# A change to a kernel

A Trainium2 kernel in raw Bass. Each change is traced through the code before it is run; then its result is given, and at the end why.

## The inputs

From the reference program:

~~~python
kernel_name = 'mk_xattn_ffn_d1_seqx_r4_4b1ec3'
~~~

The reference program's inputs, by name, type and shape:

~~~text
x: float32 [4, 512, 512]
ctx_512: float32 [4, 512, 128]
L0_xattn_Wq: float32 [128, 128]
L0_xattn_Wk: float32 [128, 128]
L0_xattn_gamma_raw: float32 []
L0_ffn_gate_w: float32 [8, 512]
L0_ffn_w1: float32 [8, 512, 352]
L0_ffn_w3: float32 [8, 512, 352]
L0_ffn_w2: float32 [8, 352, 512]
L0_ffn_sw1: float32 [512, 704]
L0_ffn_sw3: float32 [512, 704]
L0_ffn_sw2: float32 [704, 512]
~~~

## The kernel

This version passes the check below. Parts that the changes do not touch are left out, as marked.

~~~python
from contextlib import ExitStack
import concourse.bass as bass
from concourse import mybir
ALU = mybir.AluOpType
ACT = mybir.ActivationFunctionType
F32 = mybir.dt.float32
BF16 = mybir.dt.bfloat16
F16 = mybir.dt.float16
I32 = mybir.dt.int32
AX = mybir.AxisListType
RMAX = bass.bass_isa.ReduceOp.max
RADD = bass.bass_isa.ReduceOp.add
P = 128
B, N, DM = 4, 512, 512
DC = 128
HEADS, DH = 4, 32
TOPK_KEEP = int(N * 0.3)
NT = N // P
KC = DM // P
TT = B * NT
E, FI = 8, 352
FS = 2 * FI
SC = -(-FS // P)
FC = -(-FI // P)
SLOTS = 2
PAIRS = TT * P * SLOTS
ET = (PAIRS + E * (P - 1)) // P
HALVINGS = 12
BITS = 24
RANKS = 8
LN_EPS = 1e-5
SIM_SCALE = 1.0 / (float(DH) ** 0.5 * HEADS)
def landed(j, par):
    return 8 * (j + 2 - par)
def chunk_rows(width, c):
    return min(P, width - c * P)
def build(nc, x, ctxt, wq, wk, gamma, gate_w, w1, w3, w2, sw1, sw3, sw2, out, z_dram, res_dram, y_dram):
    with ExitStack() as stack:
        def sb(name, shape, dt=F32):
            return stack.enter_context(nc.sbuf_tensor(name, shape, dt))
        def sem(name):
            return stack.enter_context(nc.semaphore(name))
# ... lines 43 to 46 left out
        w13_in = w13_sb[:].rearrange("p (g k i) -> p g k i", g=2 * E + 1, k=KC)
# ... lines 48 to 51 left out
        def over_w2(at, width):
            return w2_sb[:, at:at + width]
        x1 = [over_w2(i * NT * DM, NT * DM).rearrange("p (t n) -> p t n", t=NT) for i in range(2)]
# ... lines 55 to 58 left out
        def in_room(at, width):
            return room[:, at:at + width]
        S = in_room(0, NT * N).rearrange("p (t n) -> p t n", t=NT)
        A = in_room(NT * N, NT * N).rearrange("p (t n) -> p t n", t=NT)
# ... lines 63 to 86 left out
        ssil = over_w2(4 * NT * DM + SC * N, N)
        junk = sb("junk", [P, 2, N], mybir.dt.uint8)
        gam = sb("gam", [P, 4])
        pows = sb("pows", [P, BITS + 1])
        wtab = sb("wtab", [P, BITS + 1])
        big = sb("big", [P, 1])
        tD = sb("tD", [P, NT])
        cnt = sb("cnt", [P, NT])
        okc = sb("okc", [P, NT])
        thr = sb("thr", [P, NT])
        top8 = sb("top8", [P, NT, RANKS])
        oh8 = sb("oh8", [P, NT, RANKS])
        missed = sb("missed", [P, 2])
        redo = sb("redo", [1, 1], I32)
        st1 = sb("st1", [P, NT, 6])
        mv1 = sb("mv1", [P, NT, 2])
        mv2 = sb("mv2", [P, NT, 2])
        sc1 = sb("sc1", [P, 3, NT])
        sc2 = sb("sc2", [P, 3, NT])
        mhalf = sb("mhalf", [P, NT])
        lg = sb("lg", [P, TT, E])
        ps = stack.enter_context(nc.psum_tensor("ps", [P, 8, 512], F32))
        def bank(i):
            return ps[:, i, :]
        sems = {}
        def sm(name):
            if name not in sems:
                sems[name] = sem(name)
            return sems[name]
# ... lines 116 to 138 left out
        INV_T = 2
        HG0 = 4
        EZ, EH, EHT, EY = 0, 1, 5, 6
        def store_res(sp, b):
            sp.wait_ge(sm("y_added"), NT * (b + 1))
            sp.dma_start(res_dram[b * N:(b + 1) * N].rearrange("(t p) n -> p t n", p=P), x1[b % 2]).then_inc(sm("res_out"), 16)
        @block.sync
        def _(sp):
            sp.dma_start(wqk[:, 0, :], wq[:]).then_inc(sm("wq_in"), 16)
            sp.dma_start(wqk[:, 1, :], wk[:]).then_inc(sm("wq_in"), 16)
            sp.dma_start(gw_in, gate_w[:]).then_inc(sm("wq_in"), 16)
            sp.dma_start(gam[:, 0:1], gamma[:].broadcast_to([P, 1])).then_inc(sm("gamma_in"), 16)
            def load_batch(b):
                if b == 0:
                    sp.dma_start(c_in, ctxt[b].rearrange("(t p) d -> p t d", p=P)).then_inc(sm(f"ctx_in{b % 2}"), 16)
                if b >= 2:
                    sp.wait_ge(sm("res_out"), 16 * (b - 1))
                sp.dma_start(x1[b % 2], x[b].rearrange("(t p) n -> p t n", p=P)).then_inc(sm(f"x_in{b % 2}"), 16)
            load_batch(0)
            sp.dma_start(sw13_in[:, 0], sw1.rearrange("(k p) i -> p k i", p=P)).then_inc(sm("sw13_in"), 16)
# ... lines 159 to 165 left out
            sp.wait_ge(sm("sw_high"), 2)
            for g in range(2 * E):
                src = (w1, w3)[g // E][g % E]
                sp.dma_start(w13_in[:, g + 1], src.rearrange("(k p) i -> p k i", p=P)).then_inc(sm(f"w13_in{g % 4}"), 16)
            for b in range(B):
                sp.wait_ge(sm("z_done"), NT * (b + 1))
                sp.dma_start(z_dram[b * N:(b + 1) * N].rearrange("(t p) n -> p t n", p=P), z).then_inc(sm("z_out"), 16)
                if b >= 1:
                    store_res(sp, b - 1)
# ... lines 175 to 177 left out
            sp.wait_ge(sm("res_out"), 16 * B)
            sp.wait_ge(sm("z_out"), 16 * B)
            sp.wait_ge(sm("tokid_made"), 1)
            fullf = FI // P
# ... lines 182 to 184 left out
            def store_y(j, par):
                sp.wait_ge(sm("y_done"), j + 1)
                sp.dma_start(y_dram[bass.ds(j, 1)].rearrange("a p n -> (a p) n"), ysb[par]).then_inc(sm(f"y_out{par}"), 16)
            for j in range(5):
                store_y(j, j % 2)
# ... lines 190 to 201 left out
        def _(gp):
            made = [0]
            def const(ins):
                ins.then_inc(consts, 1)
                made[0] += 1
                gp.wait_ge(consts, made[0])
            const(gp.memset(ones, 1.0))
            const(gp.memset(mhalf[:], -0.5))
            const(gp.memset(half[:], 0.5))
            for i in range(BITS + 1):
                const(gp.memset(pows[:, i:i + 1], 2.0 ** -i))
            const(gp.affine_select(out=ident[:], in_=ones, compare_op=ALU.is_equal, fill=0.0, base=0,
                                   pattern=[[-1, P]], channel_multiplier=1))
            gp.sem_inc(sm("ident_made"), 1)
            const(gp.affine_select(out=tri, in_=ones, compare_op=ALU.is_gt, fill=0.0, base=0,
                                   pattern=[[1, P]], channel_multiplier=-1))
            const(gp.iota(iota_q, pattern=[[1, P]], base=0, channel_multiplier=0, allow_small_or_imprecise_dtypes=True))
# ... lines 219 to 221 left out
            gp.sem_inc(sm("consts_made"), 1)
            step = sm("pool_step")
            steps = [0]
            def link(ins):
                ins.then_inc(step, 1)
                steps[0] += 1
                gp.wait_ge(step, steps[0])
            def norm(which):
                gp.wait_ge(sm("squares_summed"), which + 1)
                link(gp.partition_all_reduce(wnorm[:, which, 1:2], wnorm[:, which, 0:1], P, RADD))
                gp.tensor_tensor(wnorm[:, which, 2:3], wnorm[:, which, 1:2], half[:], ALU.pow).then_inc(sm("wnorm_made"), 1)
            def blend(b):
                gp.wait_ge(sm("stats1"), NT * (b + 1))
                gp.wait_ge(sm("gamma_made"), 1)
                link(gp.tensor_scalar(sc1[:, 0, :], mv1[:, :, 1], LN_EPS, None, ALU.add))
                link(gp.tensor_tensor(sc1[:, 1, :], sc1[:, 0, :], mhalf[:], ALU.pow))
                link(gp.tensor_scalar(sc1[:, 0, :], sc1[:, 1, :], gam[:, 2:3], None, ALU.mult))
                link(gp.tensor_tensor(sc1[:, 1, :], sc1[:, 0, :], mv1[:, :, 0], ALU.mult))
                link(gp.tensor_scalar(sc1[:, 2, :], sc1[:, 1, :], -1.0, None, ALU.mult))
                link(gp.tensor_scalar(sc1[:, 0, :], sc1[:, 0, :], 1.0, None, ALU.add))
                for t in range(NT):
                    gp.tensor_scalar(x1[b % 2][:, t, :], x1[b % 2][:, t, :], sc1[:, 0, t:t + 1], sc1[:, 2, t:t + 1],
                                     ALU.mult, ALU.add).then_inc(sm("blended"), 1)
            def normed(b):
                gp.wait_ge(sm("stats2"), NT * (b + 1))
                link(gp.tensor_scalar(sc2[:, 0, :], mv2[:, :, 1], LN_EPS, None, ALU.add))
                link(gp.tensor_tensor(sc2[:, 1, :], sc2[:, 0, :], mhalf[:], ALU.pow))
                link(gp.tensor_tensor(sc2[:, 0, :], sc2[:, 1, :], mv2[:, :, 0], ALU.mult))
                link(gp.tensor_scalar(sc2[:, 2, :], sc2[:, 0, :], -1.0, None, ALU.mult))
                for t in range(NT):
                    gp.tensor_scalar(z[:, t, :], x1[b % 2][:, t, :], sc2[:, 1, t:t + 1], sc2[:, 2, t:t + 1],
                                     ALU.mult, ALU.add).then_inc(sm("z_done"), 1)
            def find_missed(b):
                gp.wait_ge(sm("missed_set"), b + 1)
                gp.partition_all_reduce(missed[:, 1:2], missed[:, 0:1], P, RMAX).then_inc(sm("missed_any"), 1)
            for b in range(B):
                blend(b)
                if b == 0:
                    norm(0)
                find_missed(b)
                normed(b)
                if b == 1:
                    norm(1)
            gp.wait_ge(sm("z_out"), 16 * B)
            gp.wait_ge(sm("tokid_made"), 1)
            gp.wait_ge(sm("attn_idle"), 1)
            def gather(j, par, first):
                if not first:
                    gp.wait_ge(sm(f"gathered{par}"), landed(j - 2, par))
                    gp.sem_inc(sm("pool_pass"), 1)
                gp.tensor_copy(gidx[par][:], tokid[:, bass.ds(j, 1)]).then_inc(sm("gidx_made"), 1)
                if not first:
                    gp.wait_ge(sm("zg_turned"), j - 1)
                    gp.sem_inc(sm("pool_pass"), 1)
                gp.wait_ge(sm("gidx_made"), j + 1)
                gp.sem_inc(sm("pool_pass"), 1)
                gp.indirect_dma_start(out=zg[par], out_offset=None, in_=z_dram[:],
                                      in_offset=bass.IndirectOffsetOnAxis(ap=gidx[par][:], axis=0)).then_inc(sm(f"gathered{par}"), 16)
            for j in range(3):
                gather(j, j % 2, j < 2)
# ... lines 282 to 287 left out
            for t in range(TT):
                for s, row in ((0, row0), (1, row1)):
                    gp.indirect_dma_start(out=row[:, t, :], out_offset=None, in_=y_dram.rearrange("j p n -> (j p) n"),
                                          in_offset=bass.IndirectOffsetOnAxis(ap=posi[:, s, t:t + 1], axis=0)).then_inc(sm(f"rows_in{t}"), 16)
        ACT_TILES = {True: 2, False: 2}
        def split_tiles(b):
            n = ACT_TILES[b == 0]
            return list(range(NT - n)), list(range(NT - n, NT))
        AT_STEP = [3, 3, 3, 3]
        STEPS = SC + NT
        def squares_at(b, s):
            n = 2 * (b * STEPS + s - 5)
            return [g for g in (n, n + 1) if 0 <= g < 2 * E]
        def split_at(b, s):
            g = b * STEPS + s - STEPS - 7
            return [g] if 0 <= g < 2 * E else []
        def halving_range(s):
            return range(sum(AT_STEP[:s]), sum(AT_STEP[:s + 1])) if s < len(AT_STEP) else []
        def counted(b, i):
            before = sum(len(split_tiles(c)[1]) for c in range(b)) * HALVINGS
            return before + (i + 1) * len(split_tiles(b)[1])
        @block.scalar
        def _(act):
            act.wait_ge(sm("gamma_in"), 16)
            act.activation(gam[:, 1:2], gam[:, 0:1], ACT.Tanh, scale=0.5).then_inc(sm("gamma_tanh"), 1)
            act.wait_ge(sm("w_psum"), 1)
            act.copy(wT[:], ps[:, 0, 0:2 * DC].rearrange("p (a d) -> p a d", a=2)).then_inc(sm("w_ev"), 1)
            act.copy(gwT[:], ps[:, 1, 0:KC * E].rearrange("p (k e) -> p k e", e=E)).then_inc(sm("w_ev"), 1)
            def project(b):
                act.wait_ge(sm("ctx_turned"), b + 1)
                if b:
                    act.wait_ge(sm("qk_made"), 2 * b)
                act.copy(cT, bank(0)).then_inc(sm("cT_done"), 1)
                act.wait_ge(sm("qk_made"), 2 * b + 1)
                if b:
                    act.wait_ge(sm("sim_made"), NT * b)
                act.copy(qT, bank(1)).then_inc(sm("qk_done"), 1)
                act.wait_ge(sm("qk_made"), 2 * b + 2)
                act.copy(kT, bank(2)).then_inc(sm("qk_done"), 1)
                for t in range(NT):
                    act.wait_ge(sm("sim_made"), NT * b + t + 1)
                    if b:
                        act.wait_ge(sm("masked"), NT * b)
                    act.activation(S[:, t, :], bank((t + 3) % 4), ACT.Identity, scale=SIM_SCALE).then_inc(sm("sim_done"), 1)
                if b + 1 < B:
                    act.dma_start(c_in, ctxt[b + 1].rearrange("(t p) d -> p t d", p=P)).then_inc(sm(f"ctx_in{(b + 1) % 2}"), 16)
            def lift(b):
                act.wait_ge(sm("tA_set"), HALVINGS * b + 1)
                if b:
                    act.wait_ge(sm("z_out"), 16 * b)
                    act.wait_ge(sm("z_turned"), KC * b)
                for t in range(NT):
                    act.activation(A[:, t, :], S[:, t, :], ACT.Identity, bias=wtab[:, 0:1]).then_inc(sm("lifted"), 1)
            def tanh(b):
                for t in range(NT):
                    act.wait_ge(sm("top_done"), NT * b + t + 1)
                    act.activation(A[:, t, :], S[:, t, :], ACT.Tanh, scale=0.5).then_inc(sm("tanh_done"), 1)
            def count(b, i):
                act.wait_ge(sm("tA_set"), HALVINGS * b + i + 1)
                for t in split_tiles(b)[1]:
                    act.activation(bank(t), S[:, t, :], ACT.Sign, bias=tD[:, t:t + 1], scale=-1.0,
                                   accum_out=cnt[:, t:t + 1]).then_inc(sm("counted"), 1)
            def turn_z(b):
                for k in range(KC):
                    act.wait_ge(sm("z_turned"), KC * b + k + 1)
                    if b >= 2:
                        act.wait_ge(sm("s_up"), SC * (b - 1))
                    act.copy(zT[b % 2][:, 0, k, :], bank(k)).then_inc(sm("zT_high"), 1)
            def square_shared():
                act.wait_ge(sm("sw13_in"), 32)
                for a in range(2):
                    act.activation(w13_sb[:, (2 + a) * KC * FS:(3 + a) * KC * FS], w13_sb[:, a * KC * FS:(a + 1) * KC * FS], ACT.Square,
                                   accum_out=wsq[:, a:a + 1]).then_inc(sm("squared"), 1)
                act.activation(w13_sb[:, 4 * KC * FS:4 * KC * FS + KC * E], gwT[:].rearrange("p k e -> p (k e)"), ACT.Square,
                               accum_out=wsq[:, 2:3]).then_inc(sm("squared"), 1)
            def square_expert(g):
                act.wait_ge(sm(f"w13_in{g % 4}"), 16 * (g // 4 + 1))
                if g:
                    act.wait_ge(sm("squared"), 3 + g)
                act.activation(w13_in[:, 0], w13_in[:, g + 1], ACT.Square, accum_out=wsq[:, 3 + g:4 + g]).then_inc(sm("squared"), 1)
            def high_shared():
                act.wait_ge(sm("scaled"), 1)
                for a in range(2):
                    act.activation(sw13_v[:, a, :, 0, :], sw13_in[:, a], ACT.Identity, scale=scl[:, 0, 0:1]).then_inc(sm("sw_high"), 1)
                act.activation(gw16[:, :, 0, :], gwT[:], ACT.Identity, scale=scl[:, 0, 0:1]).then_inc(sm("sw_high"), 1)
            def high_expert(g):
                act.wait_ge(sm("scaled"), 2)
                if g:
                    act.wait_ge(sm("w_low"), g)
                act.activation(w13_v[:, g, :, 0, :], w13_in[:, g + 1], ACT.Identity, scale=scl[:, 1, 0:1]).then_inc(sm("w_high"), 1)
            def silu(b, c):
                m = chunk_rows(FS, c)
                g = SC * b + c
                act.wait_ge(sm("s_up"), g + 1)
                if g >= 1:
                    act.wait_ge(sm("hg_done"), g)
                act.activation(ssil[0:m], bank(HG0 + 2 * (c % 2))[0:m], ACT.Silu, scale=scl[0:m, 0, 1:2]).then_inc(sm("silu_done"), 1)
            project(0)
            for i in range(HALVINGS):
                count(0, i)
                if i == 0:
                    lift(0)
                if i == HALVINGS // 2:
                    square_shared()
            high_shared()
            tanh(0)
            turn_z(0)
            for b in range(B):
                if b + 1 < B:
                    project(b + 1)
                for s in range(SC + NT):
# ... lines 399 to 404 left out
                    if b + 1 < B:
                        for i in halving_range(s):
                            count(b + 1, i)
                            if i == 0:
                                lift(b + 1)
                        if s == 5:
                            tanh(b + 1)
                    elif s == 0:
# ... lines 413 to 416 left out
            def silu_e(j, par):
                act.wait_ge(sm("e_up"), j + 1)
                act.activation(esil[par], bank(EH + 2 * par)[:, 0:FI], ACT.Silu, scale=scl[:, 1, 1:2]).then_inc(sm("e_silu"), 1)
            def zg_ev(j, par):
                act.wait_ge(sm("zg_turned"), j + 1)
                act.copy(zgT[par][:, 0], bank(EZ).rearrange("p (k n) -> p k n", k=KC)).then_inc(sm("zgT_high"), 1)
            def hgT_ev(j, par):
                act.wait_ge(sm("e_hturned"), j + 1)
                act.copy(hgT[par][:, 0:FC - 1, :], bank(EHT)[:, 0:(FC - 1) * P].rearrange("p (c n) -> p c n", n=P)).then_inc(sm("hgT_done"), 1)
                last = chunk_rows(FI, FC - 1)
                act.copy(hgT[par][0:last, FC - 1, :], bank(EHT)[0:last, (FC - 1) * P:FC * P]).then_inc(sm("hgT_done"), 1)
            def e_step(s, par, lo=True):
                if not isinstance(s, int) or s < ET:
                    if not isinstance(s, int) or s >= 2:
# ... lines 431 to 449 left out
        def _(dve):
            step = sm("dve_step")
            steps = [0]
            def link(ins):
                ins.then_inc(step, 1)
                steps[0] += 1
                dve.wait_ge(step, steps[0])
            def follow(ins):
                ins.then_inc(step, 1)
                steps[0] += 1
            def settle():
                dve.wait_ge(step, steps[0])
            dve.wait_ge(sm("gamma_tanh"), 1)
            link(dve.tensor_scalar(gam[:, 2:3], gam[:, 1:2], -0.5, 0.5, ALU.mult, ALU.add))
            dve.tensor_scalar(gam[:, 3:4], gam[:, 1:2], 0.125, 0.125, ALU.mult, ALU.add).then_inc(sm("gamma_made"), 1)
            def stats1(b):
                dve.wait_ge(sm(f"x_in{b % 2}"), 16 * (b // 2 + 1))
                for t in range(NT):
                    link(dve.bn_stats(st1[:, t, :], x1[b % 2][:, t, :]))
                    dve.bn_aggr(mv1[:, t, :], st1[:, t, :]).then_inc(sm("stats1"), 1)
            def open_range(b):
                dve.wait_ge(sm("sim_done"), NT * (b + 1))
                dve.wait_ge(sm("consts_made"), 1)
                link(dve.tensor_reduce(big[:], S, AX.XY, ALU.max, apply_absolute_value=True))
                link(dve.tensor_scalar(big[:].bitcast(I32), big[:].bitcast(I32), 0x7F800000, None, ALU.bitwise_and))
                link(dve.tensor_scalar(wtab[:], pows[:], big[:, 0:1], 2.0, ALU.mult, ALU.mult))
                dve.memset(tD[:], 0.0).then_inc(sm("t_zero"), 1)
                dve.wait_ge(sm("t_zero"), b + 1)
                dve.sem_inc(sm("tA_set"), 1)
            def halve(b, i):
                dt, at = split_tiles(b)
                for t in dt:
                    follow(dve.tensor_scalar(junk[:, t, :], S[:, t, :], tD[:, t:t + 1], None, ALU.is_ge, ALU.add,
                                             accum_out=cnt[:, t:t + 1]))
                settle()
                d = slice(dt[0], dt[-1] + 1)
                a = slice(at[0], at[-1] + 1)
                link(dve.tensor_scalar(okc[:, d], cnt[:, d], float(TOPK_KEEP), -0.5, ALU.is_ge, ALU.add))
                link(dve.scalar_tensor_tensor(tD[:, d], okc[:, d], wtab[:, i:i + 1], tD[:, d], ALU.mult, ALU.add))
                dve.wait_ge(sm("counted"), counted(b, i))
                link(dve.tensor_scalar(okc[:, a], cnt[:, a], float(N - 2 * TOPK_KEEP), -0.5, ALU.is_le, ALU.add))
                ins = dve.scalar_tensor_tensor(tD[:, a], okc[:, a], wtab[:, i:i + 1], tD[:, a], ALU.mult, ALU.add)
                if i + 1 < HALVINGS:
                    ins.then_inc(sm("tA_set"), 1)
                else:
                    link(ins)
            def pick(b):
                link(dve.tensor_scalar(thr[:], tD[:], wtab[:, HALVINGS:HALVINGS + 1], None, ALU.add))
                for t in range(NT):
                    follow(dve.tensor_scalar(bank(t), S[:, t, :], thr[:, t:t + 1], None, ALU.is_lt, ALU.add,
                                             accum_out=cnt[:, t:t + 1]))
                settle()
                for t in range(NT):
                    dve.wait_ge(sm("lifted"), NT * b + t + 1)
                    follow(dve.tensor_tensor(A[:, t, :], bank(t), A[:, t, :], ALU.mult))
                settle()
                for t in range(NT):
                    dve.max(top8[:, t, :], A[:, t, :]).then_inc(sm("top_done"), 1)
                link(dve.tensor_scalar(okc[:], cnt[:], float(TOPK_KEEP - N - 1), None, ALU.add))
                link(dve.tensor_tensor(oh8[:], iota_e[:].unsqueeze(1).broadcast_to([P, NT, RANKS]),
                                       okc[:].unsqueeze(2).broadcast_to([P, NT, RANKS]), ALU.is_equal))
                link(dve.tensor_reduce(missed[:, 0:1], oh8[:], AX.XY, ALU.add))
                dve.tensor_scalar(missed[:, 0:1], missed[:, 0:1], float(NT), None, ALU.is_lt).then_inc(sm("missed_set"), 1)
                dve.wait_ge(sm("top_done"), NT * (b + 1))
                link(dve.tensor_tensor(oh8[:], oh8[:], top8[:], ALU.mult))
                link(dve.tensor_reduce(thr[:], oh8[:], AX.X, ALU.add))
                link(dve.tensor_scalar(thr[:], thr[:], wtab[:, 0:1], wtab[:, BITS:BITS + 1], ALU.subtract, ALU.subtract))
                dve.wait_ge(sm("missed_any"), b + 1)
                link(dve.tensor_copy(redo[:], missed[0:1, 1:2]))
                any_missed = dve.value_load(redo[0:1, 0:1], min_val=0, max_val=1)
                per = NT + 2
                base = (per * (BITS - HALVINGS) + 1) * b
                with dve.If(any_missed > 0):
                    with dve.Fori(HALVINGS, BITS) as i:
                        for t in range(NT):
                            dve.tensor_scalar(bank(t), S[:, t, :], tD[:, t:t + 1], None, ALU.is_ge, ALU.add,
                                              accum_out=cnt[:, t:t + 1]).then_inc(sm("redone"), 1)
                        dve.wait_ge(sm("redone"), base + NT + (i - HALVINGS) * per)
                        dve.tensor_scalar(okc[:], cnt[:], float(TOPK_KEEP), -0.5, ALU.is_ge, ALU.add).then_inc(sm("redone"), 1)
                        dve.wait_ge(sm("redone"), base + NT + 1 + (i - HALVINGS) * per)
                        dve.scalar_tensor_tensor(tD[:], okc[:], wtab[:, bass.ds(i, 1)], tD[:], ALU.mult, ALU.add).then_inc(sm("redone"), 1)
                        dve.wait_ge(sm("redone"), base + NT + 2 + (i - HALVINGS) * per)
                        dve.sem_inc(sm("dve_pass"), 1)
                    dve.tensor_scalar(thr[:], tD[:], wtab[:, BITS:BITS + 1], None, ALU.subtract).then_inc(sm("redone"), 1)
                    dve.wait_ge(sm("redone"), base + per * (BITS - HALVINGS) + 1)
                    dve.sem_inc(sm("dve_pass"), 1)
                with dve.Else():
                    dve.sem_inc(sm("redone"), per * (BITS - HALVINGS) + 1)
            def mask(b):
                for t in range(NT):
                    follow(dve.tensor_scalar(bank(t), S[:, t, :], thr[:, t:t + 1], None, ALU.is_ge))
                settle()
                for t in range(NT):
                    dve.wait_ge(sm("tanh_done"), NT * b + t + 1)
                    dve.scalar_tensor_tensor(A[:, t, :], A[:, t, :], 1.0, bank(t), ALU.add, ALU.mult).then_inc(sm("masked"), 1)
                dve.wait_ge(sm("masked"), NT * (b + 1))
                for t in range(NT):
                    dve.wait_ge(sm("blended"), NT * b + t + 1)
                    follow(dve.scalar_tensor_tensor(x1[b % 2][:, t, :], A[:, t, :], gam[:, 3:4], x1[b % 2][:, t, :], ALU.mult, ALU.add))
                settle()
            def join(b):
                for t in range(NT):
                    dve.wait_ge(sm("a_turned"), NT * b + t + 1)
                    dve.scalar_tensor_tensor(x1[b % 2][:, t, :], bank(t), gam[:, 3:4], x1[b % 2][:, t, :], ALU.mult, ALU.add).then_inc(sm("joined"), 1)
                for t in range(NT):
                    dve.wait_ge(sm("joined"), NT * b + t + 1)
                    link(dve.bn_stats(st1[:, t, :], x1[b % 2][:, t, :]))
                    dve.bn_aggr(mv2[:, t, :], st1[:, t, :]).then_inc(sm("stats2"), 1)
            def sum_squares(which):
                parts = wsq[:, 3:3 + 2 * E] if which else wsq[:, 0:3]
                dve.wait_ge(sm("squared"), (0, 3)[which] + parts.shape[1])
                dve.tensor_reduce(wnorm[:, which, 0:1], parts, AX.X, ALU.add).then_inc(sm("squares_summed"), 1)
            def scale(which):
                top = wnorm[:, which, 2:3]
                to, back = scl[:, which, 0:1], scl[:, which, 1:2]
                dve.wait_ge(sm("wnorm_made"), which + 1)
                link(dve.tensor_scalar(top.bitcast(I32), top.bitcast(I32), 0x7F800000, None, ALU.bitwise_and))
                link(dve.tensor_scalar(top, top, 2.0 ** -60, None, ALU.max))
                link(dve.reciprocal(to, top))
                link(dve.tensor_scalar(back, top, 2.0 ** -14, None, ALU.mult))
                dve.tensor_scalar(to, to, 2.0 ** 14, None, ALU.mult).then_inc(sm("scaled"), 1)
                dve.wait_ge(sm("scaled"), which + 1)
            def low_shared():
                for a in range(2):
                    dve.wait_ge(sm("sw_high"), a + 1)
                    dve.scalar_tensor_tensor(sw13_v[:, a, :, 1, :], sw13_in[:, a], scl[:, 0, 0:1], sw13_v[:, a, :, 0, :],
                                             ALU.mult, ALU.subtract).then_inc(sm("sw_low"), 1)
                dve.wait_ge(sm("sw_high"), 3)
                dve.scalar_tensor_tensor(gw16[:, :, 1, :], gwT[:], scl[:, 0, 0:1], gw16[:, :, 0, :],
                                         ALU.mult, ALU.subtract).then_inc(sm("sw_low"), 1)
            def low_expert(g):
                dve.wait_ge(sm("w_high"), g + 1)
                dve.scalar_tensor_tensor(w13_v[:, g, :, 1, :], w13_in[:, g + 1], scl[:, 1, 0:1], w13_v[:, g, :, 0, :],
                                         ALU.mult, ALU.subtract).then_inc(sm("w_low"), 1)
            def low_z(b):
                for k in range(KC):
                    dve.wait_ge(sm("zT_high"), KC * b + k + 1)
                    dve.tensor_tensor(zT[b % 2][:, 1, k, :], bank(k), zT[b % 2][:, 0, k, :], ALU.subtract).then_inc(sm("zT_done"), 1)
            def logits(b):
                dve.wait_ge(sm("lg_made"), b + 1)
                dve.tensor_scalar(lg[:, b * NT:(b + 1) * NT, :], bank(0)[:, 0:NT * E].rearrange("p (t e) -> p t e", e=E),
                                  scl[:, 0, 1:2], None, ALU.mult).then_inc(sm("lg_done"), 1)
            def hidden(b, c):
                m = chunk_rows(FS, c)
                dve.wait_ge(sm("silu_done"), SC * b + c + 1)
                if b:
                    dve.wait_ge(sm("s_down"), NT * b)
                dve.scalar_tensor_tensor(hgs[0:m, c, :], bank(HG0 + 2 * (c % 2) + 1)[0:m], scl[0:m, 0, 1:2], ssil[0:m],
                                         ALU.mult, ALU.mult).then_inc(sm("hg_done"), 1)
            def add_y(b, t):
                dve.wait_ge(sm("s_down"), NT * b + t + 1)
                dve.wait_ge(sm("z_done"), NT * (b + 1))
                dve.tensor_tensor(x1[b % 2][:, t, :], bank(HG0 + t), x1[b % 2][:, t, :], ALU.add).then_inc(sm("y_added"), 1)
            def v(i):
                return rt[:, i, :].rearrange("p (t e) -> p t e", e=E)
            def over_e(ap):
                return ap.unsqueeze(2).broadcast_to([P, TT, E])
            def over_t(ap, n=TT):
                return ap.unsqueeze(1).broadcast_to([P, n, E])
            W0, W1, POS0, POS1, Q0, J0 = 0, 1, 2, 3, 4, 6
            def route_a():
                dve.wait_ge(sm("lg_done"), B)
                link(dve.tensor_reduce(r16[:, 8, :], lg[:], AX.X, ALU.max))
                dve.tensor_tensor(v(0), lg[:], over_e(r16[:, 8, :]), ALU.subtract).then_inc(sm("lg_shifted"), 1)
            def first_of(prob, best, oh, tmp):
                link(dve.tensor_tensor(v(tmp), v(prob), over_e(best), ALU.is_equal))
                link(dve.tensor_scalar(v(tmp), v(tmp), -float(E), float(E), ALU.mult, ALU.add))
                link(dve.tensor_tensor(v(tmp), v(tmp), over_t(iota_e[:]), ALU.add))
                link(dve.tensor_reduce(r16[:, 9, :], v(tmp), AX.X, ALU.min))
                link(dve.tensor_tensor(v(oh), over_t(iota_e[:]), over_e(r16[:, 9, :]), ALU.is_equal))
# ... lines 620 to 635 left out
            def route_c():
                dve.wait_ge(sm("ranked"), 1)
                T = v(1)
# ... lines 639 to 676 left out
            def invert(c):
                s, t = c // TT, c % TT
                if c >= 2:
                    dve.wait_ge(sm("inv_used"), c - 1)
                else:
                    dve.wait_ge(sm("etab_made"), 1)
                dve.tensor_scalar(qoh[c % 2], iota_q, r16[:, Q0 + s, t:t + 1], None, ALU.is_equal).then_inc(sm("inv_made"), 1)
                dve.tensor_scalar(joh[c % 2], iota_j, r16[:, J0 + s, t:t + 1], tok[:, t:t + 1], ALU.is_equal, ALU.mult).then_inc(sm("inv_made"), 1)
            stats1(0)
            open_range(0)
            for i in range(HALVINGS):
                halve(0, i)
            sum_squares(0)
            scale(0)
            low_shared()
            pick(0)
            mask(0)
            join(0)
            low_z(0)
            logits(0)
            for b in range(B):
                if b + 1 < B:
                    stats1(b + 1)
                    open_range(b + 1)
                for s in range(SC + NT):
                    if s < SC:
                        hidden(b, s)
# ... lines 704 to 711 left out
                    if b + 1 < B:
                        for i in halving_range(s):
                            halve(b + 1, i)
                        if s == 4:
                            pick(b + 1)
                        if s == 5:
                            mask(b + 1)
                        if s == 7:
                            join(b + 1)
                    else:
                        if s == 0:
# ... lines 723 to 735 left out
            def low_row(j, par):
                dve.wait_ge(sm("zgT_high"), j + 1)
                dve.tensor_tensor(zgT[par][:, 1], bank(EZ).rearrange("p (k n) -> p k n", k=KC), zgT[par][:, 0],
                                  ALU.subtract).then_inc(sm("zgT_done"), 1)
            low_row(0, 0)
            def e_step(s, par):
# ... lines 742 to 769 left out
        def _(pe):
# ... lines 771 to 779 left out
            def similar(b):
# ... lines 781 to 788 left out
                for a in range(2):
                    pe.matmul(bank(1 + a), wT[:, a, :], cT, start=True, stop=True).then_inc(sm("qk_made"), 1)
                pe.wait_ge(sm("qk_done"), 2 * (b + 1))
                for t in range(NT):
                    pe.matmul(bank((t + 3) % 4), qT[:, t * P:(t + 1) * P], kT, start=True, stop=True).then_inc(sm("sim_made"), 1)
            def turn_a(b):
                pe.wait_ge(sm("masked"), NT * (b + 1))
                for t in range(NT):
                    for j in range(NT):
                        ins = pe.transpose(bank(t)[:, j * P:(j + 1) * P], A[:, j, t * P:(t + 1) * P], ident[:])
                    ins.then_inc(sm("a_turned"), 1)
            def turn_z(b):
                pe.wait_ge(sm("z_done"), NT * (b + 1))
                for k in range(KC):
                    for t in range(NT):
                        ins = pe.transpose(bank(k)[:, t * P:(t + 1) * P], z[:, t, k * P:(k + 1) * P], ident[:])
                    ins.then_inc(sm("z_turned"), 1)
                pe.wait_ge(sm("zT_done"), KC * (b + 1))
                for t in range(NT):
# ... lines 808 to 824 left out
            def shared_down(b, t):
                pe.wait_ge(sm("hg_done"), SC * (b + 1))
                for c in range(SC):
                    m = chunk_rows(FS, c)
                    ins = pe.matmul(bank(HG0 + t), hgs[0:m, c, t * P:(t + 1) * P], sw2_sb[0:m, c, :],
                                    start=(c == 0), stop=(c == SC - 1))
                ins.then_inc(sm("s_down"), 1)
            def invert(c):
                pe.wait_ge(sm("inv_made"), 2 * c + 2)
                pe.matmul(bank(INV_T)[:, 0:ET], qoh[c % 2], joh[c % 2], start=(c == 0), stop=(c == SLOTS * TT - 1)).then_inc(sm("inv_used"), 1)
# ... lines 835 to 838 left out
            for b in range(B):
                if b + 1 < B:
                    similar(b + 1)
                for s in range(SC + NT):
# ... lines 843 to 846 left out
                            pe.wait_ge(sm("sw2_in"), 32)
                        shared_down(b, s - SC)
                    if b + 1 < B:
                        if s == 6:
                            turn_a(b + 1)
                    else:
                        if s == 2:
                            pe.wait_ge(sm("chosen"), 1)
                            pe.matmul(bank(0)[:, 0:TT * E], tri, rt[:, 0, :], start=True, stop=True)
                            pe.matmul(bank(1)[:, 0:TT * E], ones, rt[:, 0, :], start=True, stop=True).then_inc(sm("ranked"), 1)
                        if s >= 6:
                            for c in range(SLOTS * TT * (s - 6) // 5, SLOTS * TT * (s - 5) // 5):
# ... lines 859 to 864 left out
            def turn_rows(j, par):
                pe.wait_ge(sm(f"gathered{par}"), landed(j, par))
                for k in range(KC):
                    ins = pe.transpose(bank(EZ)[:, k * P:(k + 1) * P], zg[par][:, k * P:(k + 1) * P], ident[:])
                ins.then_inc(sm("zg_turned"), 1)
# ... lines 870 to 879 left out
            def turn_hidden(j, par):
                pe.wait_ge(sm("e_hg"), j + 1)
                for c in range(FC):
                    m = chunk_rows(FI, c)
                    ins = pe.transpose(bank(EHT)[0:m, c * P:(c + 1) * P], ehg[par][:, c * P:c * P + m], ident[:])
                ins.then_inc(sm("e_hturned"), 1)
            def down(j, par):
                e = pe.value_load(etab[0:1, bass.ds(j, 1)], min_val=0, max_val=E - 1)
                pe.wait_ge(sm("hgT_done"), 2 * j + 2)
                for c in range(FC):
                    m = chunk_rows(FI, c)
                    ins = pe.matmul(bank(EY + par), hgT[par][0:m, c, :],
                                    w2_v[0:m, bass.ds(e, 1), c, :].rearrange("p a n -> p (a n)"),
                                    start=(c == 0), stop=(c == FC - 1))
                ins.then_inc(sm("e_down"), 1)
# ... lines 895 to 922 left out
_W = ["L0_ffn_gate_w", "L0_ffn_w1", "L0_ffn_w3", "L0_ffn_w2", "L0_ffn_sw1", "L0_ffn_sw3", "L0_ffn_sw2"]
def kernel(**inputs):
# ... lines 925 to 929 left out
    for name in ["x", "ctx_512", "L0_xattn_Wq", "L0_xattn_Wk", "L0_xattn_gamma_raw"] + _W:
# ... lines 931 to 934 left out
        args.append(nc.dram_tensor(f"in_{name}", a.shape, F32, kind="ExternalInput").ap())
    args.append(nc.dram_tensor("out_0", (TT * P, DM), F32, kind="ExternalOutput").ap())
    args.append(nc.dram_tensor("z_rows", (TT * P, DM), F32, kind="Internal").ap())
    args.append(nc.dram_tensor("res_rows", (TT * P, DM), F32, kind="Internal").ap())
    args.append(nc.dram_tensor("y_rows", (ET, P, DM), F32, kind="Internal").ap())
# ... lines 940 to 943 left out
~~~

## The check

Each version is built for the chip and then run in the instruction-level simulator with its race detector on. The run must end, and the outputs must be finite and agree with the reference within bounds. A version can fail by a data race, a semaphore race, a deadlock, NaN or inf, wrong values, a read of memory that it has not written, or a refusal by the build. The simulator fills memory that was never written with NaN and refuses most reads of bytes that still belong to an earlier tile.

## Change 1, to the kernel above

~~~diff
--- before.py
+++ after.py
@@ -25,7 +25,11 @@
 SLOTS = 2
 PAIRS = TT * P * SLOTS
 ET = (PAIRS + E * (P - 1)) // P
-HALVINGS = 12
+HALVINGS = 9
+SHIFT = 0.68
+RANGE = 2.25
+assert SHIFT > ((TOPK_KEEP - 1) / (N - TOPK_KEEP + 1)) ** 0.5
+assert RANGE > SHIFT + ((N - TOPK_KEEP) / TOPK_KEEP) ** 0.5
 BITS = 24
 RANKS = 8
 LN_EPS = 1e-5
@@ -87,9 +91,9 @@
         ssil = over_w2(4 * NT * DM + SC * N, N)
         junk = sb("junk", [P, 2, N], mybir.dt.uint8)
         gam = sb("gam", [P, 4])
-        pows = sb("pows", [P, BITS + 1])
-        wtab = sb("wtab", [P, BITS + 1])
-        big = sb("big", [P, 1])
+        halves = sb("halves", [P, BITS + 1])
+        mv3 = sb("mv3", [P, NT, 2])
+        sc3 = sb("sc3", [P, 8, NT])
         tD = sb("tD", [P, NT])
         cnt = sb("cnt", [P, NT])
         okc = sb("okc", [P, NT])
@@ -99,6 +103,7 @@
         missed = sb("missed", [P, 2])
         redo = sb("redo", [1, 1], I32)
         st1 = sb("st1", [P, NT, 6])
+        st3 = sb("st3", [P, NT, 6])
         mv1 = sb("mv1", [P, NT, 2])
         mv2 = sb("mv2", [P, NT, 2])
         sc1 = sb("sc1", [P, 3, NT])
@@ -166,6 +171,8 @@
             sp.wait_ge(sm("sw_high"), 2)
             for g in range(2 * E):
                 src = (w1, w3)[g // E][g % E]
+                if g >= 4:
+                    sp.wait_ge(sm(f"w13_in{g % 4}"), 16 * (g // 4))
                 sp.dma_start(w13_in[:, g + 1], src.rearrange("(k p) i -> p k i", p=P)).then_inc(sm(f"w13_in{g % 4}"), 16)
             for b in range(B):
                 sp.wait_ge(sm("z_done"), NT * (b + 1))
@@ -209,7 +216,7 @@
             const(gp.memset(mhalf[:], -0.5))
             const(gp.memset(half[:], 0.5))
             for i in range(BITS + 1):
-                const(gp.memset(pows[:, i:i + 1], 2.0 ** -i))
+                const(gp.memset(halves[:, i:i + 1], RANGE / 2 * 2.0 ** -i))
             const(gp.affine_select(out=ident[:], in_=ones, compare_op=ALU.is_equal, fill=0.0, base=0,
                                    pattern=[[-1, P]], channel_multiplier=1))
             gp.sem_inc(sm("ident_made"), 1)
@@ -230,6 +237,25 @@
                 gp.wait_ge(sm("squares_summed"), which + 1)
                 link(gp.partition_all_reduce(wnorm[:, which, 1:2], wnorm[:, which, 0:1], P, RADD))
                 gp.tensor_tensor(wnorm[:, which, 2:3], wnorm[:, which, 1:2], half[:], ALU.pow).then_inc(sm("wnorm_made"), 1)
+            def standard(b):
+                RS, BIAS, TS, TB = 0, 1, 2, 3
+                gp.wait_ge(sm("stats3"), NT * (b + 1))
+                link(gp.tensor_tensor(sc3[:, 5, :], mv3[:, :, 0], mv3[:, :, 0], ALU.mult))
+                link(gp.tensor_scalar(sc3[:, 6, :], sc3[:, 5, :], 1e-10, 1e-37, ALU.mult, ALU.add))
+                link(gp.tensor_tensor(sc3[:, 4, :], sc3[:, 6, :], mv3[:, :, 1], ALU.add))
+                link(gp.tensor_tensor(sc3[:, RS, :], sc3[:, 4, :], mhalf[:], ALU.pow))
+                link(gp.tensor_tensor(sc3[:, 5, :], sc3[:, RS, :], mv3[:, :, 0], ALU.mult))
+                gp.tensor_scalar(sc3[:, BIAS, :], sc3[:, 5, :], -1.0, SHIFT, ALU.mult, ALU.add).then_inc(sm("standard_set"), 1)
+                link(gp.tensor_tensor(sc3[:, 6, :], sc3[:, 4, :], sc3[:, RS, :], ALU.mult))
+                link(gp.tensor_scalar(sc3[:, TS, :], sc3[:, 6, :], SIM_SCALE / 2, None, ALU.mult))
+                link(gp.tensor_scalar(sc3[:, 5, :], sc3[:, TS, :], -SHIFT, None, ALU.mult))
+                link(gp.tensor_scalar(sc3[:, 6, :], mv3[:, :, 0], SIM_SCALE / 2, None, ALU.mult))
+                gp.tensor_tensor(sc3[:, TB, :], sc3[:, 5, :], sc3[:, 6, :], ALU.add).then_inc(sm("tanh_set"), 1)
+            def add_a(b):
+                for t in range(NT):
+                    gp.wait_ge(sm("masked"), NT * b + t + 1)
+                    gp.wait_ge(sm("blended"), NT * b + t + 1)
+                    gp.tensor_tensor(x1[b % 2][:, t, :], x1[b % 2][:, t, :], A[:, t, :], ALU.add).then_inc(sm("a_added"), 1)
             def blend(b):
                 gp.wait_ge(sm("stats1"), NT * (b + 1))
                 gp.wait_ge(sm("gamma_made"), 1)
@@ -255,13 +281,15 @@
                 gp.wait_ge(sm("missed_set"), b + 1)
                 gp.partition_all_reduce(missed[:, 1:2], missed[:, 0:1], P, RMAX).then_inc(sm("missed_any"), 1)
             for b in range(B):
+                standard(b)
                 blend(b)
                 if b == 0:
                     norm(0)
+                if b == 2:
+                    norm(1)
                 find_missed(b)
+                add_a(b)
                 normed(b)
-                if b == 1:
-                    norm(1)
             gp.wait_ge(sm("z_out"), 16 * B)
             gp.wait_ge(sm("tokid_made"), 1)
             gp.wait_ge(sm("attn_idle"), 1)
@@ -289,11 +317,11 @@
                 for s, row in ((0, row0), (1, row1)):
                     gp.indirect_dma_start(out=row[:, t, :], out_offset=None, in_=y_dram.rearrange("j p n -> (j p) n"),
                                           in_offset=bass.IndirectOffsetOnAxis(ap=posi[:, s, t:t + 1], axis=0)).then_inc(sm(f"rows_in{t}"), 16)
-        ACT_TILES = {True: 2, False: 2}
+        ACT_TILES = {True: 2, False: 3}
         def split_tiles(b):
             n = ACT_TILES[b == 0]
             return list(range(NT - n)), list(range(NT - n, NT))
-        AT_STEP = [3, 3, 3, 3]
+        AT_STEP = [1, 2, 2, 2, 2]
         STEPS = SC + NT
         def squares_at(b, s):
             n = 2 * (b * STEPS + s - 5)
@@ -328,20 +356,16 @@
                     act.wait_ge(sm("sim_made"), NT * b + t + 1)
                     if b:
                         act.wait_ge(sm("masked"), NT * b)
-                    act.activation(S[:, t, :], bank((t + 3) % 4), ACT.Identity, scale=SIM_SCALE).then_inc(sm("sim_done"), 1)
+                    act.wait_ge(sm("standard_set"), b + 1)
+                    act.activation(S[:, t, :], bank((t + 3) % 4), ACT.Identity, scale=sc3[:, 0, t:t + 1],
+                                   bias=sc3[:, 1, t:t + 1]).then_inc(sm("sim_done"), 1)
                 if b + 1 < B:
                     act.dma_start(c_in, ctxt[b + 1].rearrange("(t p) d -> p t d", p=P)).then_inc(sm(f"ctx_in{(b + 1) % 2}"), 16)
-            def lift(b):
-                act.wait_ge(sm("tA_set"), HALVINGS * b + 1)
-                if b:
-                    act.wait_ge(sm("z_out"), 16 * b)
-                    act.wait_ge(sm("z_turned"), KC * b)
-                for t in range(NT):
-                    act.activation(A[:, t, :], S[:, t, :], ACT.Identity, bias=wtab[:, 0:1]).then_inc(sm("lifted"), 1)
             def tanh(b):
                 for t in range(NT):
                     act.wait_ge(sm("top_done"), NT * b + t + 1)
-                    act.activation(A[:, t, :], S[:, t, :], ACT.Tanh, scale=0.5).then_inc(sm("tanh_done"), 1)
+                    act.wait_ge(sm("tanh_set"), b + 1)
+                    act.activation(A[:, t, :], S[:, t, :], ACT.Tanh, scale=sc3[:, 2, t:t + 1], bias=sc3[:, 3, t:t + 1]).then_inc(sm("tanh_done"), 1)
             def count(b, i):
                 act.wait_ge(sm("tA_set"), HALVINGS * b + i + 1)
                 for t in split_tiles(b)[1]:
@@ -385,8 +409,6 @@
             project(0)
             for i in range(HALVINGS):
                 count(0, i)
-                if i == 0:
-                    lift(0)
                 if i == HALVINGS // 2:
                     square_shared()
             high_shared()
@@ -405,8 +427,6 @@
                     if b + 1 < B:
                         for i in halving_range(s):
                             count(b + 1, i)
-                            if i == 0:
-                                lift(b + 1)
                         if s == 5:
                             tanh(b + 1)
                     elif s == 0:
@@ -467,14 +487,13 @@
                 for t in range(NT):
                     link(dve.bn_stats(st1[:, t, :], x1[b % 2][:, t, :]))
                     dve.bn_aggr(mv1[:, t, :], st1[:, t, :]).then_inc(sm("stats1"), 1)
-            def open_range(b):
+            def sim_stats(b):
+                for t in range(NT):
+                    dve.wait_ge(sm("sim_made"), NT * b + t + 1)
+                    link(dve.bn_stats(st3[:, t, :], bank((t + 3) % 4)))
+                    dve.bn_aggr(mv3[:, t, :], st3[:, t, :]).then_inc(sm("stats3"), 1)
+                link(dve.memset(tD[:], RANGE / 2))
                 dve.wait_ge(sm("sim_done"), NT * (b + 1))
-                dve.wait_ge(sm("consts_made"), 1)
-                link(dve.tensor_reduce(big[:], S, AX.XY, ALU.max, apply_absolute_value=True))
-                link(dve.tensor_scalar(big[:].bitcast(I32), big[:].bitcast(I32), 0x7F800000, None, ALU.bitwise_and))
-                link(dve.tensor_scalar(wtab[:], pows[:], big[:, 0:1], 2.0, ALU.mult, ALU.mult))
-                dve.memset(tD[:], 0.0).then_inc(sm("t_zero"), 1)
-                dve.wait_ge(sm("t_zero"), b + 1)
                 dve.sem_inc(sm("tA_set"), 1)
             def halve(b, i):
                 dt, at = split_tiles(b)
@@ -485,26 +504,27 @@
                 d = slice(dt[0], dt[-1] + 1)
                 a = slice(at[0], at[-1] + 1)
                 link(dve.tensor_scalar(okc[:, d], cnt[:, d], float(TOPK_KEEP), -0.5, ALU.is_ge, ALU.add))
-                link(dve.scalar_tensor_tensor(tD[:, d], okc[:, d], wtab[:, i:i + 1], tD[:, d], ALU.mult, ALU.add))
+                link(dve.scalar_tensor_tensor(tD[:, d], okc[:, d], RANGE / 2 * 2.0 ** -i, tD[:, d], ALU.mult, ALU.add))
                 dve.wait_ge(sm("counted"), counted(b, i))
                 link(dve.tensor_scalar(okc[:, a], cnt[:, a], float(N - 2 * TOPK_KEEP), -0.5, ALU.is_le, ALU.add))
-                ins = dve.scalar_tensor_tensor(tD[:, a], okc[:, a], wtab[:, i:i + 1], tD[:, a], ALU.mult, ALU.add)
+                ins = dve.scalar_tensor_tensor(tD[:, a], okc[:, a], RANGE / 2 * 2.0 ** -i, tD[:, a], ALU.mult, ALU.add)
                 if i + 1 < HALVINGS:
                     ins.then_inc(sm("tA_set"), 1)
                 else:
                     link(ins)
             def pick(b):
-                link(dve.tensor_scalar(thr[:], tD[:], wtab[:, HALVINGS:HALVINGS + 1], None, ALU.add))
+                link(dve.tensor_scalar(thr[:], tD[:], RANGE / 2 * 2.0 ** -HALVINGS, None, ALU.add))
+                if b:
+                    dve.wait_ge(sm("z_out"), 16 * b)
+                    dve.wait_ge(sm("z_turned"), KC * b)
                 for t in range(NT):
                     follow(dve.tensor_scalar(bank(t), S[:, t, :], thr[:, t:t + 1], None, ALU.is_lt, ALU.add,
                                              accum_out=cnt[:, t:t + 1]))
+                    follow(dve.scalar_tensor_tensor(A[:, t, :], S[:, t, :], thr[:, t:t + 1], S[:, t, :], ALU.is_lt, ALU.mult))
                 settle()
                 for t in range(NT):
-                    dve.wait_ge(sm("lifted"), NT * b + t + 1)
-                    follow(dve.tensor_tensor(A[:, t, :], bank(t), A[:, t, :], ALU.mult))
-                settle()
-                for t in range(NT):
                     dve.max(top8[:, t, :], A[:, t, :]).then_inc(sm("top_done"), 1)
+            def pick_rank(b):
                 link(dve.tensor_scalar(okc[:], cnt[:], float(TOPK_KEEP - N - 1), None, ALU.add))
                 link(dve.tensor_tensor(oh8[:], iota_e[:].unsqueeze(1).broadcast_to([P, NT, RANKS]),
                                        okc[:].unsqueeze(2).broadcast_to([P, NT, RANKS]), ALU.is_equal))
@@ -513,7 +533,6 @@
                 dve.wait_ge(sm("top_done"), NT * (b + 1))
                 link(dve.tensor_tensor(oh8[:], oh8[:], top8[:], ALU.mult))
                 link(dve.tensor_reduce(thr[:], oh8[:], AX.X, ALU.add))
-                link(dve.tensor_scalar(thr[:], thr[:], wtab[:, 0:1], wtab[:, BITS:BITS + 1], ALU.subtract, ALU.subtract))
                 dve.wait_ge(sm("missed_any"), b + 1)
                 link(dve.tensor_copy(redo[:], missed[0:1, 1:2]))
                 any_missed = dve.value_load(redo[0:1, 0:1], min_val=0, max_val=1)
@@ -527,30 +546,26 @@
                         dve.wait_ge(sm("redone"), base + NT + (i - HALVINGS) * per)
                         dve.tensor_scalar(okc[:], cnt[:], float(TOPK_KEEP), -0.5, ALU.is_ge, ALU.add).then_inc(sm("redone"), 1)
                         dve.wait_ge(sm("redone"), base + NT + 1 + (i - HALVINGS) * per)
-                        dve.scalar_tensor_tensor(tD[:], okc[:], wtab[:, bass.ds(i, 1)], tD[:], ALU.mult, ALU.add).then_inc(sm("redone"), 1)
+                        dve.scalar_tensor_tensor(tD[:], okc[:], halves[:, bass.ds(i, 1)], tD[:], ALU.mult, ALU.add).then_inc(sm("redone"), 1)
                         dve.wait_ge(sm("redone"), base + NT + 2 + (i - HALVINGS) * per)
                         dve.sem_inc(sm("dve_pass"), 1)
-                    dve.tensor_scalar(thr[:], tD[:], wtab[:, BITS:BITS + 1], None, ALU.subtract).then_inc(sm("redone"), 1)
+                    dve.tensor_scalar(thr[:], tD[:], RANGE / 2 * 2.0 ** -BITS, None, ALU.subtract).then_inc(sm("redone"), 1)
                     dve.wait_ge(sm("redone"), base + per * (BITS - HALVINGS) + 1)
                     dve.sem_inc(sm("dve_pass"), 1)
                 with dve.Else():
                     dve.sem_inc(sm("redone"), per * (BITS - HALVINGS) + 1)
             def mask(b):
                 for t in range(NT):
-                    follow(dve.tensor_scalar(bank(t), S[:, t, :], thr[:, t:t + 1], None, ALU.is_ge))
+                    follow(dve.tensor_scalar(bank(t), S[:, t, :], thr[:, t:t + 1], gam[:, 3:4], ALU.is_ge, ALU.mult))
                 settle()
                 for t in range(NT):
                     dve.wait_ge(sm("tanh_done"), NT * b + t + 1)
                     dve.scalar_tensor_tensor(A[:, t, :], A[:, t, :], 1.0, bank(t), ALU.add, ALU.mult).then_inc(sm("masked"), 1)
-                dve.wait_ge(sm("masked"), NT * (b + 1))
-                for t in range(NT):
-                    dve.wait_ge(sm("blended"), NT * b + t + 1)
-                    follow(dve.scalar_tensor_tensor(x1[b % 2][:, t, :], A[:, t, :], gam[:, 3:4], x1[b % 2][:, t, :], ALU.mult, ALU.add))
-                settle()
             def join(b):
                 for t in range(NT):
                     dve.wait_ge(sm("a_turned"), NT * b + t + 1)
-                    dve.scalar_tensor_tensor(x1[b % 2][:, t, :], bank(t), gam[:, 3:4], x1[b % 2][:, t, :], ALU.mult, ALU.add).then_inc(sm("joined"), 1)
+                    dve.wait_ge(sm("a_added"), NT * b + t + 1)
+                    dve.tensor_tensor(x1[b % 2][:, t, :], bank(t), x1[b % 2][:, t, :], ALU.add).then_inc(sm("joined"), 1)
                 for t in range(NT):
                     dve.wait_ge(sm("joined"), NT * b + t + 1)
                     link(dve.bn_stats(st1[:, t, :], x1[b % 2][:, t, :]))
@@ -683,13 +698,14 @@
                 dve.tensor_scalar(qoh[c % 2], iota_q, r16[:, Q0 + s, t:t + 1], None, ALU.is_equal).then_inc(sm("inv_made"), 1)
                 dve.tensor_scalar(joh[c % 2], iota_j, r16[:, J0 + s, t:t + 1], tok[:, t:t + 1], ALU.is_equal, ALU.mult).then_inc(sm("inv_made"), 1)
             stats1(0)
-            open_range(0)
+            sim_stats(0)
             for i in range(HALVINGS):
                 halve(0, i)
             sum_squares(0)
             scale(0)
             low_shared()
             pick(0)
+            pick_rank(0)
             mask(0)
             join(0)
             low_z(0)
@@ -697,7 +713,7 @@
             for b in range(B):
                 if b + 1 < B:
                     stats1(b + 1)
-                    open_range(b + 1)
+                    sim_stats(b + 1)
                 for s in range(SC + NT):
                     if s < SC:
                         hidden(b, s)
@@ -712,11 +728,12 @@
                     if b + 1 < B:
                         for i in halving_range(s):
                             halve(b + 1, i)
-                        if s == 4:
+                        if s == 5:
                             pick(b + 1)
-                        if s == 5:
+                        if s == 6:
+                            pick_rank(b + 1)
                             mask(b + 1)
-                        if s == 7:
+                        if s == 8:
                             join(b + 1)
                     else:
                         if s == 0:
@@ -847,7 +864,7 @@
                             pe.wait_ge(sm("sw2_in"), 32)
                         shared_down(b, s - SC)
                     if b + 1 < B:
-                        if s == 6:
+                        if s == 7:
                             turn_a(b + 1)
                     else:
                         if s == 2:
~~~

### Trace

1. The diff in order.
   - Constants: HALVINGS 12 to 9, SHIFT 0.68, RANGE 2.25, two asserts.
   - SBUF: `pows`, `wtab`, `big` leave; `halves`, `mv3`, `sc3`, `st3` arrive.
   - SP: `w13_in{g % 4}` waited before each load from g=4.
   - Pool: fills `halves`; `standard` (stats3, standard_set, tanh_set); `add_a` (a_added, x1, A); `norm(1)` moved.
   - Split: three ACT tiles for b≥1; AT_STEP [1,2,2,2,2].
   - ACT: S uses sc3 scale and bias; `lift` gone; tanh uses sc3.
   - DVE: `sim_stats` replaces `open_range`; immediates in `halve`; `pick` writes A; `pick_rank` split off; `mask` multiplies by gam; `join` adds.
   - Order: pick s=5, rank and mask s=6, turn_a s=7, join s=8.

2. Numbers. TOPK_KEEP = 153. sqrt(152/360) = 0.650 < 0.68. sqrt(359/153) = 1.532, plus 0.68 = 2.212 < 2.25. Both asserts hold, so the 153rd value of a standardised row lies in (0, 2.25). tD starts at 1.125; step 0 moves ±0.5625, step 8 moves 1.125/512; the remaining half-width is 1.125·2^-9, exactly what `pick` adds. In the redo, index i of `halves` is 1.125·2^-i, continuing from 9. `base` uses the same HALVINGS: 6·15+1 = 91 per batch in both branches.

3. Does `A = (S < thr) * S` give usable ranks? The wanted value is positive, so the zeros of excluded elements rank below it. okc = cnt + 153 − 512 − 1 is the zero-based rank below thr. The bracket is about 0.0044 wide, under one element on average, well inside eight. top8 holds S exactly, so dropping the lift subtraction is right.

4. Does tanh get the old argument? std = sc3[4]·RS; TS = std·SIM_SCALE/2; TB = −SHIFT·TS + mean·SIM_SCALE/2. With S = (sim−mean)/std + SHIFT, S·TS+TB = sim·SIM_SCALE/2. It agrees. The gate: A now carries gam[:,3], which is equal on all partitions, so the transpose also carries it; `join` and `add_a` add both halves once. Rounding S near 1.2 could tie two close values rarely, a negligible effect.

5. PSUM in `sim_stats`. DVE reads bank 3,0,1,2 after sim_made 4b+1..4b+4. Could ACT read the same bank then? ACT's S activation waits `standard_set` b+1, Pool reaches that only after `stats3` 4(b+1), and each bn_aggr follows a linked bn_stats. All four bank reads are finished first. PE writes each of these banks before its sim_made; while DVE reads bank 3, PE is on bank 0 or later. PE waits qk_done before the sims, so ACT's copies of banks 1 and 2 are over too. VectorE may read fp32 PSUM.

6. The new ACT tile, bank 1. count(b,0) waits tA_set 9b+1, raised after sim_done 4(b+1), so bank 1 is evacuated. For b≥1 the main output of DVE's `halve` goes to junk[0] only. `pick` writes banks 0..3 after `counted` of i=8: for b=1, 18+27=45. tA_set: one plus eight per batch = 9. AT_STEP sums to 9, finishing at s=4; pick follows at s=5.

7. Removed waits. `consts_made` in DVE guarded iota_e and the table. Who orders them now? Pool waits for every const before `standard`; standard_set → ACT → sim_done → DVE. Ordered. gam[:,3:4] in `mask`: missed_any comes from Pool after `blend` waited gamma_made, before the first mask. Ordered. The z waits that `lift` held are in `pick`: z_out 16b and z_turned 4b, before the first A write. `lifted` and `t_zero` have no printed waiter left.

8. A and x1. ACT tanh on A[t] waits top_done, past DVE's max. Pool add_a waits masked and blended at 4b+t+1; join waits a_turned and a_added; stats2 then releases `normed`, so Pool's z write follows the A reads even if z lies in A. PE and Pool both only read A. Next-batch A writes sit after join in DVE order.

9. Reuse of sc3, mv3. stats3 of b+1 comes after DVE waited sim_done, tanh_done and a_added of b. So RS/BIAS and TS/TB are no longer read by ACT, and Pool is past its mv3 reads. Inside `standard`, the BIAS op reads sc3[5] without a link, and sc3[5] is rewritten two linked ops later. Is that a race? Both are elementwise on the same partitions; the Trainium skill on the GPSIMD engine says a core starts instruction N+1 when its share of N is done, and completion of the linked ops needs all eight cores. Each core has therefore finished the BIAS read. Every other dependent pair is linked.

10. Deadlock, batch 0: DVE stats1, sim_stats → Pool standard(0) → ACT S → sim_done → halve. Pool blend(0), norm(0) needs squares_summed, issued before pick. pick_rank → find_missed → missed_any → mask → add_a and turn_a → join → normed. No cycle. Loop b=0: s=5 pick(1), ACT tanh(1) at s=5; s=6 mask; PE s=7 turn_a; DVE s=8 join. Each waits on an equal or earlier step.

11. `norm(1)` now sits after blend(2) and before find_missed(2). Squares run at global steps 5..12, ending at b=1, s=2. The calls sum_squares(1) and scale(1) are in omitted lines; in the passing code sum_squares(1) had to precede the missed_any wait of batch 2 at b=1, s=4, since Pool ran norm(1) before find_missed(2). For sum_squares(1) that is still before s=6, and stats1(2) and sim_stats(2) are printed ahead of the step loop, so blend(2) can finish. No cycle.

12. SP waits: g=4 waits w13_in0 ≥16, the earlier load only; delays but needs no engine. z_out of b−1 is issued before pick(b) needs it; store_res(b−2) depends on earlier add_y work. The place of low_z(b+1) and turn_z(b+1) is left out; nothing printed puts them before join at s=8.

13. Operands: scalar_tensor_tensor with S twice starts in one quadrant; two fp32 pointer scalars in `mask` share a dtype; bn_stats takes 512 elements as before; Pool touches only SBUF. Space grows by roughly 150 bytes per partition.

14. Weighing: no fault followed to a failure. The riskiest new access is DVE's bank read in `sim_stats` beside ACT's evacuation, closed by `act.wait_ge(sm("standard_set"), b + 1)`; next is the unlinked BIAS read in `standard`. The forecast is a pass.

Verdict before the run: it passes the check (chance of passing: 82 in 100).

### Result

The version passed the check.

## Why change 1 passed

A near version failed with a semaphore race:

~~~text
SemaphoreRace: Activation (I-862) waits for semaphore $111 w13_in0 >= 16, which can be met by SP (I-66) (incremented it to 16) and also by SP (I-78) (incremented it to 64): on hardware the wait may pass after either.
~~~

From that version to this one:

~~~diff
--- before.py
+++ after.py
@@ -27,5 +27,5 @@
 ET = (PAIRS + E * (P - 1)) // P
 HALVINGS = 9
-SHIFT = 0.655
+SHIFT = 0.68
 RANGE = 2.25
 assert SHIFT > ((TOPK_KEEP - 1) / (N - TOPK_KEEP + 1)) ** 0.5
@@ -172,4 +172,6 @@
             for g in range(2 * E):
                 src = (w1, w3)[g // E][g % E]
+                if g >= 4:
+                    sp.wait_ge(sm(f"w13_in{g % 4}"), 16 * (g // 4))
                 sp.dma_start(w13_in[:, g + 1], src.rearrange("(k p) i -> p k i", p=P)).then_inc(sm(f"w13_in{g % 4}"), 16)
             for b in range(B):
@@ -239,5 +241,7 @@
                 RS, BIAS, TS, TB = 0, 1, 2, 3
                 gp.wait_ge(sm("stats3"), NT * (b + 1))
-                link(gp.tensor_scalar(sc3[:, 4, :], mv3[:, :, 1], 1e-30, None, ALU.max))
+                link(gp.tensor_tensor(sc3[:, 5, :], mv3[:, :, 0], mv3[:, :, 0], ALU.mult))
+                link(gp.tensor_scalar(sc3[:, 6, :], sc3[:, 5, :], 1e-10, 1e-37, ALU.mult, ALU.add))
+                link(gp.tensor_tensor(sc3[:, 4, :], sc3[:, 6, :], mv3[:, :, 1], ALU.add))
                 link(gp.tensor_tensor(sc3[:, RS, :], sc3[:, 4, :], mhalf[:], ALU.pow))
                 link(gp.tensor_tensor(sc3[:, 5, :], sc3[:, RS, :], mv3[:, :, 0], ALU.mult))
@@ -282,9 +286,9 @@
                 if b == 0:
                     norm(0)
+                if b == 2:
+                    norm(1)
                 find_missed(b)
                 add_a(b)
                 normed(b)
-                if b == 1:
-                    norm(1)
             gp.wait_ge(sm("z_out"), 16 * B)
             gp.wait_ge(sm("tokid_made"), 1)
~~~

The easiest place to break is the shared load semaphores. Sixteen expert loads use four semaphores, so `w13_in0` counts g = 0, 4, 8 and 12, reaching 16, 32, 48 and 64. ACT's `square_expert(0)` waits `w13_in0` >= 16.

In the near version SP issued all sixteen loads with no wait between them. The message pairs I-66 (to 16) with I-78 (to 64), likely the loads of g = 0 and g = 12. With four increments in flight, 16 does not name load 0. The Trainium skill's page on DMA gives the same rule: a DMA's 16 is made up of separate +1s from engines that finish independently (up to sixteen of them), and two DMAs in flight on one semaphore can fill each other's count. That hazard is real on the chip, though not run there.

The added lines `if g >= 4:` and `sp.wait_ge(sm(f"w13_in{g % 4}"), 16 * (g // 4))` close it. Load 12 is issued only after `w13_in0` has reached 48, so one load per semaphore is in flight and >= 16 can first be met by load 0 alone.

The kernel before the change had no such SP wait and passed. There ACT's `lift(1)` waited `z_out` >= 16, for a store that SP issues after all sixteen loads, before `square_expert(0)`; likely that wait protected it, and this change moved it to DVE's `pick`.

The new bank reads in `sim_stats` stay safe through `act.wait_ge(sm("standard_set"), b + 1)`.

The trace in hindsight. The forecast was right.

The trace still missed the main risk. Step 12 read the new SP wait as one that "delays but needs no engine". It never asked what `square_expert(0)`'s wait could be met by without it. Step 14 ranked the `sim_stats` bank reads first.

The pass settles, for the checker, the unlinked BIAS read of step 9 and the moved `norm(1)` of step 11. Step 11 rested on left-out calls to `sum_squares(1)` and `scale(1)`, and step 12 on the unseen places of `low_z` and `turn_z`. Recounted and right: 91 per batch, `counted` 45, `tA_set` 9, squares ending at b=1, s=2.

To carry over. When several DMA loads rotate over a few semaphores, check that each load is issued only after the previous load on its own semaphore has landed, or after the consumer's wait for that previous load has passed. Otherwise a consumer's wait for an early count can be filled by later loads, unless it follows a wait that already covers those loads, and moving that wait off the consumer's engine may expose it.
